# A change to a kernel

A Trainium2 kernel in raw Bass. Each change is traced through the code before it is run; then its result is given, and at the end why.

## The inputs

From the reference program:

~~~python
kernel_name = 'mk_seq_postln_d1_jaxref_r4_906d6c'
~~~

The reference program's inputs, by name, type and shape:

~~~text
L0_attn_x: float32 [8, 512, 256]
L0_attn_W_in: float32 [256, 768]
L0_attn_b_in: float32 [768]
L0_attn_short_w: float32 [768, 3]
L0_attn_short_b: float32 [768]
L0_attn_W1: float32 [3, 64]
L0_attn_b1: float32 [64]
L0_attn_f1: float32 [64]
L0_attn_W2: float32 [64, 64]
L0_attn_b2: float32 [64]
L0_attn_f2: float32 [64]
L0_attn_W3: float32 [64, 256]
L0_attn_b3: float32 [256]
L0_attn_filter_bias: float32 [256]
L0_attn_W_out: float32 [256, 256]
L0_attn_b_out: float32 [256]
L0_ffn_gate_w: float32 [16, 256]
L0_ffn_w1: float32 [16, 128, 256]
L0_ffn_w3: float32 [16, 128, 256]
L0_ffn_w2: float32 [16, 256, 128]
L0_ffn_sw1: float32 [128, 256]
L0_ffn_sw3: float32 [128, 256]
L0_ffn_sw2: float32 [256, 128]
~~~

## The kernel

This version passes the check below. Parts that the changes do not touch are left out, as marked.

~~~python
from contextlib import ExitStack
import numpy as np
import concourse.bass as bass
from concourse import mybir
F32 = mybir.dt.float32
F32R = mybir.dt.float32r
I32 = mybir.dt.int32
U32 = mybir.dt.uint32
ALU = mybir.AluOpType
ACT = mybir.ActivationFunctionType
AXX = mybir.AxisListType.X
P = 128
B, L, D = 8, 512, 256
TT = L // P
DC = D // P
UC = 3 * DC
NF = L // 2 // P
HF = 64
E, TOPK, HID = 16, 4, 128
PARTS = TOPK + 1
NTOK = B * L
ROW = D + 2
UNROLL = 8
AT_H, AT_A, AT_Y = 2, 4, 5
PAIRS = UNROLL // 2
RING = 2 * UNROLL
# ... lines 27 to 33 left out
TFULL = (CUTS[0] * L * TOPK - E * (P - 1)) // P // UNROLL
GTILE = [CUTS[1] * L * TOPK // P // UNROLL * UNROLL]
GTILE.append(NTILE - GTILE[0])
SPARE = NTILE - B * L * TOPK // P
REGION = B * L + P
NROWS = E * REGION + SPARE * P
SEG = NCLASS * E
W13, W2 = E * DC * 2 * HID, E * D
# ... lines 42 to 47 stand in the diff
PI2_HI, PI2_MID, PI2_LO = 6.28125, 0.0019350051879882812, 3.019916050561733e-07
PI_MAX = 3.1415925
def shape_constants():
# ... lines 51 to 83 left out
def after(eng, sem, value):
    if not isinstance(value, int) or value > 0:
        eng.wait_ge(sem, value)
# ... lines 87 to 90 left out
def build(nc, io, out):
    ctx = ExitStack()
    with ctx:
        def sb(name, shape, dt=F32):
            return ctx.enter_context(nc.sbuf_tensor(name, shape, dt))
        def sem(name):
            return ctx.enter_context(nc.semaphore(name))
        rows_d = nc.dram_tensor("expert_rows", [NROWS, ROW], F32, kind="Internal").ap()
        parts_d = nc.dram_tensor("token_parts", [NTOK * PARTS + NPAD, D], F32, kind="Internal").ap()
        w_out = sb("w_out", [P, DC, D])
# ... lines 101 to 106 stand in the diff
        fpar = sb("fpar", [HF, 4])
        bout = sb("bout", [P, D])
        ident = sb("ident", [P, P])
# ... lines 110 to 113 left out
        dest = sb("dest", [P, TT * TOPK], I32)
# ... lines 115 to 131 left out
        row = sb("row", [P, TT, TOPK, ROW])
        x1T = sb("x1T", [P, DC, L])
# ... lines 134 to 146 left out
        aT = sb("aT", [P, L])
# ... lines 148 to 168 left out
        tab_row = bout[0:1, 0:NTILE].bitcast(I32)
        tab_e = sb("tab_e", [1, 2 * AT_Y + NTILE + 2 * UNROLL], I32)
        pad_row = sb("pad_row", [1, E], I32)
# ... lines 172 to 180 stand in the diff
            w_in_lo = ab_("w_in_lo", [P, DC, 3 * D], F32R)
            xT_hi = ab_("xT_hi", [P, DC, L], F32R)
            xT = as_read("xT", [P, DC, L])
            xT_lo = ab_("xT_lo", [P, DC, L], F32R)
            spec = ab_("spec", [P, NF, 2, 2 * D])
            even = ab_("even", [P, NF, 2 * D])
            V = ab_("V", [P, 2, 2 * D])
# ... lines 188 to 218 stand in the diff
                             "ld_ffn", "ld_moe", "ld_route", "ld_dump"))
        ld_xT, ld_xhi, pool_xlo = sem("ld_xT"), sem("ld_xhi"), sem("pool_xlo")
        first_hi, first_lo = sem("first_hi"), sem("first_lo")
        ld_xtok = sem("ld_xtok")
        ln_bn, ln_mv, ln_var, ln_sd, ln_rstd, ln_nmr = (
            sem(n) for n in ("ln_bn", "ln_mv", "ln_var", "ln_sd", "ln_rstd", "ln_nmr"))
        k_mm, k_arg, k_sin, k_filt, k_fwd, k_even, k_sum, zeroed = (
            sem(n) for n in ("k_mm", "k_arg", "k_sin", "k_filt", "k_fwd", "k_even", "k_sum", "zeroed"))
        pe_u, pe_fwd, pe_y, pe_x1T, pe_gate, pe_h, pe_zT, pe_o, pe_sh, pe_rank = (
            sem(n) for n in ("pe_u", "pe_fwd", "pe_y", "pe_x1T", "pe_gate", "pe_h", "pe_zT", "pe_o",
                             "pe_sh", "pe_rank"))
        act_u, act_s, act_even, act_x1T, act_exp, act_silu, act_zT, act_x1, act_row = (
            sem(n) for n in ("act_u", "act_s", "act_even", "act_x1T", "act_exp", "act_silu", "act_zT", "act_x1", "act_row"))
        dve_V, dve_mul, dve_prod, dve_Y, dve_conv, dve_z, dve_y, dve_lg, dve_aT, dve_top, dve_r, dve_acc, dve_slot, dve_row = (
            sem(n) for n in ("dve_V", "dve_mul", "dve_prod", "dve_Y", "dve_conv", "dve_z", "dve_y", "dve_lg", "dve_aT", "dve_top",
                             "dve_r", "dve_acc", "dve_slot", "dve_row"))
        pool_xb, pool_conv, pool_seen, dve_seen = (sem(n) for n in ("pool_xb", "pool_conv", "pool_seen", "dve_seen"))
        act_tap = sem("act_tap")
        scattered = sem("scattered")
        stored = [sem(f"stored{q}") for q in range(2)]
        cut_made, tabled, padded, tab_made, tab_ready = sem("cut_made"), sem("tabled"), sem("padded"), sem("tab_made"), sem("tab_ready")
        ld_xt = [sem(f"ld_xt{q}") for q in range(RING)]
        t_xT, t_h, t_aT, t_y = (sem(n) for n in ("t_xT", "t_h", "t_aT", "t_y"))
# ... lines 242 to 248 stand in the diff
        end_mv, end_var, end_root, end_nmr = (sem(n) for n in ("end_mv", "end_var", "end_root", "end_nmr"))
        end_ld = [sem(f"end_ld{t}") for t in range(TT)]
        pe_sum, act_sum = sem("pe_sum"), sem("act_sum")
        ARG_N, TOP_N, SLOT_N = 7, 2 * TT + 4, 5
        TAB_AT = ((0, 3, 7, 11), (17, 22, 26, 30))
        ZEROED = 8 + UC
        BATCH_ROWS = 16 * TT * TOPK
# ... lines 256 to 288 left out
        def has_next(i):
            return not (isinstance(i, int) and i >= B - 1)
        def two_next(i):
            return not (isinstance(i, int) and i >= B - 2)
        def is_end(i):
            return isinstance(i, int) and i == B - 1
        def has_this(i):
            return not (isinstance(i, int) and i == B)
        def x1_bank(i, c):
            return c if is_end(i) else 6 + c
# ... lines 299 to 305 stand in the diff
                    turn(g, j, q, h, *b)
                    if b:
                        last(*b, 2 * j)
# ... lines 309 to 340 left out
        def _(sp):
# ... lines 342 to 371 left out
            def body(i, q, h):
# ... lines 373 to 376 left out
                if isinstance(i, int) and i == LAST_B + 1:
# ... lines 378 to 381 left out
                    for n in range(NPART):
                        sp.dma_start(w13_lo[:, n * PART:(n + 1) * PART].bitcast(F32).rearrange("p (e c n) -> p e c n", e=k, c=DC),
                                     io["w13"][n * k:(n + 1) * k].rearrange("e (c p) n -> p e c n", p=P)).then_inc(ld_w13[n], 16)
                    sp.wait_ge(pe_fwd, 2 * NF * B)
                    sp.wait_ge(dve_Y, 2 * NF * B)
                    sp.dma_start(w2_lo[:, :].bitcast(F32).rearrange("p (e d) -> p e d", e=E),
                                 io["w2"].rearrange("e h d -> h e d")).then_inc(ld_w2, 16)
                    table_row(0)
                if has_next(i):
                    sp.wait_ge(dve_r, 2 * (i + 1))
# ... lines 392 to 396 left out
            sp.wait_ge(scattered, BATCH_ROWS * CUTS[0])
            sp.wait_ge(tab_ready, 32)
            sp.wait_ge(dve_r, 2 * B)
            first_row, pad_at, calls = [], [], []
            def turn(g, j, q, h, *b):
                if not back(g, j, q, h, 0):
                    return
                if j == 0:
                    if isinstance(g, int) and g == TFULL:
                        sp.wait_ge(scattered, BATCH_ROWS * B)
                        sp.wait_ge(padded, 16 * E)
                        sp.wait_ge(tab_ready, 64)
                    calls.append(g)
                    first_row[:] = load_several(sp, tab_row[0:1, bass.ds(g * UNROLL, UNROLL)], UNROLL,
                                                f"row{len(calls)}", NROWS - P)
                after(sp, t_a, 2 * (g * PAIRS + j + 1) - RING)
                for u in (2 * j, 2 * j + 1):
                    sp.dma_start(xt[:, q * UNROLL + u, :], rows_d[bass.ds(first_row[u], P), :]).then_inc(ld_xt[q * UNROLL + u], 16)
                if isinstance(g, int) and 3 <= g < 3 + SPREAD:
# ... lines 416 to 459 left out
        def _(pool):
# ... lines 461 to 485 left out
            def body(i, q, h):
                if is0(i):
                    pool.dma_start(w13_hi[:, :].rearrange("p (e c n) -> p e c n", e=E, c=DC),
                                   io["w13"].rearrange("e (c p) n -> p e c n", p=P)).then_inc(ld_moe, 16)
                    pool.dma_start(w2_hi[:, :].rearrange("p (e d) -> p e d", e=E),
                                   io["w2"].rearrange("e h d -> h e d")).then_inc(ld_moe, 16)
# ... lines 492 to 499 left out
                if not is0(i):
                    pool.wait_ge(dve_slot, SLOT_N * i)
                    pool.wait_ge(dve_row, 3 * i)
                    late = isinstance(i, int) and i >= B - 1
# ... lines 504 to 506 left out
                    for n in range(TT * TOPK):
                        if late and n % TOPK == 0:
                            pool.wait_ge(act_row, TT * (i - 1) + n // TOPK + 1)
                        scatter(n, 1 - q, row_of(i - 1))
            def scatter(n, q, src):
                pool.indirect_dma_start(
                    out=rows_d, out_offset=bass.IndirectOffsetOnAxis(ap=slot[q][:, n:n + 1], axis=0),
                    in_=src[:, n // TOPK, n % TOPK, :], in_offset=None).then_inc(scattered, 16)
            batches(pool, body, 3, B - 3)
            def turn(g, j, q, h, *b):
                pair = back(g, j, q, h, AT_Y)
                if pair:
                    _, v, q_, _, k = pair
                    pool.wait_ge(t_goes, k + 1)
                    pool.wait_ge(t_yc, k + 1)
                    pool.sem_inc(pool_seen, 1)
                    for u in (2 * v, 2 * v + 1):
                        pool.indirect_dma_start(
                            out=parts_d,
                            out_offset=bass.IndirectOffsetOnAxis(ap=goes[:, q_ * UNROLL + u:q_ * UNROLL + u + 1].bitcast(U32), axis=0),
                            in_=ty[:, u, :], in_offset=None
# ... lines 528 to 544 left out
        def _(pe_e):
            te_ = nc.tensor
            def forward(f, src, done, i=0):
                for s in range(2):
# ... lines 549 to 551 left out
                    for part in range(2):
                        for t in range(2):
                            mm = te_.matmul(ps[:, part * D:(part + 1) * D],
# ... lines 555 to 557 left out
            def project_u(i, pieces=range(UC)):
                for n in pieces:
# ... lines 560 to 570 left out
                    for c in range(DC):
                        for part, (w, x) in enumerate(((w_in_hi, xT_hi), (w_in_lo, xT_hi), (w_in_hi, xT_lo))):
                            mm = te_.matmul(bank[n % 2][:, :], w[:, c, m * P:(m + 1) * P], x[:, c, :],
                                            start=(c == 0 and part == 0), stop=(c == DC - 1 and part == 2))
                    mm.then_inc(pe_u, 1)
            def first_piece(m):
                for part, (w, x) in enumerate(((w_in_hi, xT_hi), (w_in_lo, xT_hi), (w_in_hi, xT_lo))):
                    pe_e.wait_ge(first_lo if part else first_hi, (2 + DC, DC, DC + 1)[part])
                    for c in range(DC):
                        mm = te_.matmul(bank[0][:, :], w[:, c, m * P:(m + 1) * P], x[:, c, :],
                                        start=(c + part == 0), stop=(c == DC - 1 and part == 2))
                mm.then_inc(pe_u, 1)
            def transpose_z(i):
# ... lines 584 to 587 left out
                for t in range(TT):
                    at = t // 2 + (t % 2) * 2 * P
                    for c in range(DC):
                        mm = te_.transpose(bank[zT_bank(i) + t // 2][:, (t % 2) * D + c * P:(t % 2) * D + (c + 1) * P],
# ... lines 592 to 594 left out
            def project_out(i):
                pe_e.wait_ge(dve_y, DC * (i + 1))
                for t in range(TT):
                    for c in range(DC):
                        mm = te_.matmul(bank[4 + t // 2][:, (t % 2) * D:(t % 2 + 1) * D],
# ... lines 600 to 608 left out
            te_.matmul(bank[5][0:HF, :], fw2, h1T, start=True, stop=True).then_inc(k_mm, 1)
# ... lines 610 to 613 left out
            for t in range(TT):
                at = t // 2 + (t % 2) * 2 * P
                mm = te_.matmul(bank[2 + t // 2][:, (t % 2) * D:(t % 2 + 1) * D], h2T[:, at:at + 2 * P - 1:2],
                                fw3, start=True, stop=True)
                if t % 2:
                    mm.then_inc(k_mm, 1)
# ... lines 620 to 630 left out
            def body(i, q, h):
                if has_this(i):
                    pe_e.wait_ge(act_zT, 2 * (i + 1))
                    after(pe_e, dve_aT, i - 1)
                    for f in range(NF):
                        if is0(i):
                            pe_e.wait_ge(k_sum, 2 * (f + 1))
# ... lines 638 to 643 stand in the diff
                        gates(i)
                if has_this(i):
                    after(pe_e, dve_r, 2 * i)
                    for f in range(NF):
                        pe_e.wait_ge(dve_Y, 2 * (NF * i + f + 1))
                        for c in range(DC):
                            for s in range(2):
                                for part in range(2):
                                    mm = te_.matmul(bank[4 + c][:, s * 2 * P:(s + 1) * 2 * P],
                                                    Y[:, f, s, part * D + c * P:part * D + (c + 1) * P],
                                                    inv[:, part * NF + f, s * 2 * P:(s + 1) * 2 * P],
                                                    start=(f + s + part == 0), stop=(f == NF - 1 and s + part == 2))
                            if f == NF - 1:
                                mm.then_inc(pe_y, 1)
                if is_end(i):
                    ranks(i, 6)
                    project_out(i)
# ... lines 661 to 669 stand in the diff
                if has_next(i):
                    transpose_z(i + 1)
                if has_this(i) and not is_end(i):
                    project_out(i)
# ... lines 674 to 679 stand in the diff
                    pe_e.wait_ge(dve_acc, 2 * (i - 1))
                elif has_this(i):
                    pe_e.wait_ge(dve_V, 2 * NF * (i + 1))
                else:
                    pe_e.wait_ge(dve_slot, SLOT_N * (i - 1))
                for c in range(DC):
                    for t in range(TT):
                        mm = te_.transpose(bank[x1_bank(i, c)][:, t * P:(t + 1) * P],
                                           x1[1 - q][:, t, c * P:(c + 1) * P], ident[:, :])
                    mm.then_inc(pe_x1T, 1)
            def gates(i, to=0):
                pe_e.wait_ge(act_x1T, 2 * i)
                if has_next(i):
                    pe_e.wait_ge(act_u, UC * (i + 2))
                    after(pe_e, dve_acc, 2 * (i - 1))
                for t in range(TT):
                    for c in range(DC):
                        mm = te_.matmul(bank[to][:, t * E:(t + 1) * E], x1T[:, c, t * P:(t + 1) * P],
                                        gate[:, c, :], start=(c == 0), stop=(c == DC - 1))
                mm.then_inc(pe_gate, 1)
# ... lines 700 to 713 stand in the diff
            def ranks(i, to):
                pe_e.wait_ge(dve_top, TOP_N * i)
                if has_next(i):
                    pe_e.wait_ge(act_zT, 2 * (i + 2))
                for s in range(TT + 1):
                    at = TT - s
                    mm = te_.matmul(bank[to][:, 0:(TT + 1) * E], (ones if s else tri)[:, :],
                                    maskp[:, at:at + TT + 1, :].rearrange("p t e -> p (t e)"),
                                    start=(s == 0), stop=(s == TT))
                mm.then_inc(pe_rank, 1)
# ... lines 724 to 730 stand in the diff
                te_.matmul(ps, x_hi, w_lo, start=False, stop=False)
                return te_.matmul(ps, x_lo, w_hi, start=False, stop=last)
            expert, calls, summed = [], [], []
            def load_experts(g):
                calls.append(g)
                n = 2 * (PAIRS - AT_H + AT_Y)
                expert[:] = load_several(pe_e, tab_e[0:1, bass.ds(g * UNROLL, n)], n, f"expert{len(calls)}", E - 1)
            def turn(g, j, q, h, *b):
# ... lines 739 to 741 left out
                if pair:
                    _, v, _, _, k = pair
                    if isinstance(k, int) and k == 0:
                        pe_e.wait_ge(dve_slot, SLOT_N * B)
# ... lines 746 to 748 left out
                    for a in range(2):
                        mm = te_.transpose(bank[4 + v % 2][:, a * P:(a + 1) * P], ta[:, v % 2, a, :], ident[:, :])
                    mm.then_inc(t_aT, 1)
                pair = back(g, j, q, h, AT_H)
# ... lines 753 to 760 stand in the diff
                        for c in range(DC):
                            at = bass.ds(e * (DC * 2 * HID) + c * 2 * HID, 2 * HID)
                            mm = products((w13_hi[:, at], w13_lo[:, at]),
# ... lines 764 to 774 stand in the diff
                        for c in range(DC):
                            mm = te_.transpose(bank[j % 2][:, (a * DC + c) * P:(a * DC + c + 1) * P], xt[:, at, c * P:(c + 1) * P],
                                               ident[:, :])
                    mm.then_inc(t_xT, 1)
                pair = back(g, j, q, h, AT_Y)
                if pair:
                    _, v, _, _, k = pair
                    if isinstance(k, int) and k == 0:
                        pe_e.wait_ge(dve_acc, 2 * B)
                    pe_e.wait_ge(t_alo, k + 1)
                    for a in range(2):
                        at = bass.ds(expert[2 * j + a] * D, D)
                        mm = products((w2_hi[:, at], w2_lo[:, at]), (taT_hi[:, v % 2, a, :], taT_lo[:, v % 2, a, :]),
                                      bank[6 + v % 2][:, a * D:(a + 1) * D], True, True)
                    mm.then_inc(t_y, 1)
# ... lines 790 to 792 left out
            def sum_one(b, t):
# ... lines 794 to 802 left out
                for k in range(PARTS):
                    mm = te_.matmul(bank[4 + t // 2][:, 0:D], ident[:, :], part[k], start=(k == 0), stop=(k == PARTS - 1))
                mm.then_inc(pe_sum, 1)
# ... lines 806 to 814 left out
        def _(act):
            sc = nc.scalar
# ... lines 817 to 829 left out
            def short_conv(i, q):
                def first_tap(n):
# ... lines 832 to 840 left out
                    sc.activation(dst, up[n][:, 0:L], ACT.Identity, bias=s_b[:, m:m + 1],
                                  scale=tap(0, m)).then_inc(act_s, 1)
# ... lines 843 to 855 left out
            def x0_taps(i):
# ... lines 857 to 860 left out
                for n in range(VC, UC):
                    act.wait_ge(act_tap, 2 * DC * i + n - VC + 1)
                    sc.activation(up[n][:, 2:], up[n][:, 2:], ACT.Identity, scale=tap(2, ORDER[n])).then_inc(act_tap, 1)
            def store_acc(i, q):
                act.wait_ge(dve_acc, 2 * (i + 1))
                sc.dma_start(parts_d[bass.ds(i * L * PARTS, L * PARTS), :].rearrange("(t p k) d -> p t k d", p=P, k=PARTS)[:, :, TOPK, :],
                             acc[:, :, :]).then_inc(stored[q], 16)
            def copy_zT(i):
                after(act, pe_fwd, 2 * NF * i)
                for h in range(2):
                    act.wait_ge(pe_zT, 2 * i + h + 1)
                    sc.copy(zt[:, 2 * h:2 * h + 2, :].rearrange("p t d -> p (t d)"), bank[zT_bank(i) + h][:, :]).then_inc(act_zT, 1)
            def copy_even(n, f, src, done):
                act.wait_ge(src, 2 * (NF * n + f) + 1)
                after(act, dve_V, 2 * (NF * (n - 1) + f + 1))
                sc.copy(even[:, f, :], bank[SUMS[f][0]][:, :]).then_inc(done, 1)
# ... lines 877 to 881 left out
            def body(i, q, h):
                if has_this(i):
                    copy_even(i, 0, pe_fwd, act_even)
                if not is0(i):
                    act.wait_ge(ln_nmr, i)
                    after(act, dve_acc, 2 * (i - 2))
                    for t in range(TT):
                        sc.activation(x1[1 - q][:, t, :], r[:, t, :], ACT.Identity, bias=nmr[:, t:t + 1],
                                      scale=rstd[:, t:t + 1]).then_inc(act_x1, 1)
                if has_this(i):
                    copy_even(i, 1, pe_fwd, act_even)
                if has_this(i) and not (is0(i) or is1(i)):
# ... lines 894 to 920 stand in the diff
                    fill_rows(i - 1, 1 - q)
# ... lines 922 to 936 stand in the diff
            def turn(g, j, q, h, *b):
                pair = back(g, j, q, h, AT_A)
                if pair:
                    _, v, _, _, k = pair
                    act.wait_ge(t_aT, k + 1)
                    sc.copy(taT_hi[:, v % 2, :, :].rearrange("p a t -> p (a t)"), bank[4 + v % 2][:, 0:2 * P]).then_inc(t_ahi, 1)
                pair = back(g, j, q, h, AT_H)
                if pair:
                    _, v, _, _, k = pair
                    act.wait_ge(t_h, k + 1)
                    sc.activation(tsl[:, v % 2, :, :], bank[2 + v % 2][:, :].rearrange("p (a n) -> p a n", a=2)[:, :, 0:HID],
                                  ACT.Silu).then_inc(t_sl, 1)
                if b and j == 1:
                    copy_sum(b[0], b[1], 1)
                pair = back(g, j, q, h, 0)
                if pair:
# ... lines 953 to 958 stand in the diff
                    sc.copy(goes[:, at:at + 2], xt[:, at:at + 2, D + 1].bitcast(I32)).then_inc(t_goes, 1)
                pair = back(g, j, q, h, AT_Y)
                if pair:
                    g_, v, _, _, k = pair
                    act.wait_ge(t_y, k + 1)
                    for u in (2 * v, 2 * v + 1):
                        after(act, res_out[u], 16 * g_)
                    sc.copy(ty[:, 2 * v:2 * v + 2, :].rearrange("p a d -> p (a d)"), bank[6 + v % 2][:, :]).then_inc(t_yc, 1)
            def copy_sum(b, q, t):
                act.wait_ge(pe_sum, pe_sums(b, t))
                sc.copy(s1[q][:, t, :], bank[4 + t // 2][:, 0:D]).then_inc(act_sum, 1)
            def finish(b, q, h, half):
# ... lines 971 to 973 left out
                for t in range(half * END_HALF, (half + 1) * END_HALF):
                    sc.activation(ob[q][:, t, :], s1[q][:, t, :], ACT.Identity, bias=nmr[:, t:t + 1],
                                  scale=rstd[:, t:t + 1]).then_inc(act_x1, 1)
            def store(b, q):
                act.wait_ge(act_x1, TT * (B + b + 1))
                sc.dma_start(out[bass.ds(b, 1)].rearrange("o (t p) d -> p (o t) d", p=P), ob[q]).then_inc(stored[q], 16)
# ... lines 980 to 988 left out
            def end():
# ... lines 990 to 997 left out
                for n in range(END_HALF):
                    sc.activation(ob[q][:, n, :], s1[q][:, n, :], ACT.Identity, bias=nmr[:, n:n + 1],
                                  scale=rstd[:, n:n + 1]).then_inc(act_x1, 1)
# ... lines 1001 to 1004 left out
                sc.activation(ob[q][:, t, :], s1[q][:, t, :], ACT.Identity, bias=nmr[:, t:t + 1],
                              scale=rstd[:, t:t + 1]).then_inc(act_x1, 1)
            tiles(act, turn, 2, None, last, end)
        @block.vector
        def _(dve):
# ... lines 1010 to 1097 left out
            def product(i, f):
# ... lines 1099 to 1107 left out
                ve.tensor_tensor(prodA[:, :, :], V[:, :, :], spec[:, f, :, :], ALU.mult).then_inc(dve_mul, 1)
                ve.tensor_tensor(split(prodB[:, :, :]), split(V[:, :, :]), split(spec[:, f, :, :])[:, :, ::-1, :],
                                 ALU.mult).then_inc(dve_mul, 1)
# ... lines 1111 to 1118 left out
            def body(i, q, h):
# ... lines 1120 to 1128 left out
                if is_end(i):
                    top(i)
                if has_this(i):
                    after(dve, pe_o, 2 * i)
                    for c in range(DC):
                        dve.wait_ge(pe_y, DC * i + c + 1)
                        dve.wait_ge(pool_conv, 2 * DC * (i + 1))
                        ve.scalar_tensor_tensor(yx[:, c, :].rearrange("p (m s) -> p m s", s=2),
                                                bank[4 + c][:, :].rearrange("p (s m) -> p m s", s=2), f_bias[:, c:c + 1],
                                                x0[q][:, c, :].rearrange("p (m s) -> p m s", s=2),
# ... lines 1139 to 1168 stand in the diff
                    top(i)
                    gated(i)
                residual(i)
                if not is0(i):
                    add_shared(i, q, h)
                norm_scales(i)
                if not is0(i):
                    slots(i, q, h, 6)
                    end_rows(i - 1)
            def low13(n):
                if n % (PART // LOW) == 0:
                    dve.wait_ge(ld_w13[n // (PART // LOW)], 16)
                at = slice(n * LOW, (n + 1) * LOW)
                ve.tensor_tensor(w13_lo[:, at], w13_lo[:, at].bitcast(F32), w13_hi[:, at].bitcast(F32),
                                 ALU.subtract).then_inc(lo_made, 1)
            def low2(n):
                if n == 0:
                    dve.wait_ge(ld_w2, 16)
                at = slice(n * LOW, (n + 1) * LOW)
                ve.tensor_tensor(w2_lo[:, at], w2_lo[:, at].bitcast(F32), w2_hi[:, at].bitcast(F32),
                                 ALU.subtract).then_inc(lo_made, 1)
            def logits(i, at=0):
                lgt = bank[at][:, 0:TT * E].rearrange("p (t e) -> p t e", e=E)
                dve.wait_ge(pe_gate, i)
                ve.tensor_reduce(out=lmax[:, :], in_=lgt, axis=AXX, op=ALU.max).then_inc(dve_lg, 1)
                dve.wait_ge(dve_lg, 2 * i - 1)
                ve.tensor_tensor(lg[:, :, :], lgt, lmax[:, :].unsqueeze(2).broadcast_to([P, TT, E]),
                                 ALU.subtract).then_inc(dve_lg, 1)
            def top(i):
                n0 = TOP_N * (i - 1)
                dve.wait_ge(act_exp, i)
                dve.sem_inc(dve_seen, 1)
                for t in range(TT):
                    ve.max(m8[:, t, :], ex[:, t, :]).then_inc(dve_top, 1)
                dve.wait_ge(dve_top, n0 + TT)
                ve.tensor_reduce(out=den[:, :], in_=m8[:, :, 0:TOPK], axis=AXX, op=ALU.add).then_inc(dve_top, 1)
                for t in range(TT):
                    ve.max_index(i8[:, t, :], m8[:, t, :], ex[:, t, :]).then_inc(dve_top, 1)
                dve.wait_ge(dve_top, n0 + 2 * TT + 1)
                ve.reciprocal(rden[:, :], den[:, :]).then_inc(dve_top, 1)
                ve.tensor_tensor(onehot[:, :, :, :],
                                 eidx[:, :].unsqueeze(1).unsqueeze(1).broadcast_to([P, TT, TOPK, E]),
                                 i8[:, :, 0:TOPK].unsqueeze(3).broadcast_to([P, TT, TOPK, E]),
                                 ALU.is_equal).then_inc(dve_top, 1)
                dve.wait_ge(dve_top, n0 + 2 * TT + 3)
                after(dve, pe_rank, i - 1)
                ve.tensor_reduce(out=maskp[:, TT:2 * TT, :], in_=onehot[:, :, :, :].rearrange("p t k e -> p t e k"),
# ... lines 1216 to 1222 stand in the diff
                    dve.wait_ge(pe_sh, 2 * (i - 1) + a + 1)
                    ve.tensor_tensor(acc[:, 2 * a:2 * a + 2, :], bank[at + a][:, :].rearrange("p (t d) -> p t d", d=D),
                                     x1[1 - q][:, 2 * a:2 * a + 2, :], ALU.add).then_inc(dve_acc, 1)
            def slots(i, q, h, at):
                n0 = SLOT_N * (i - 1)
                rank = bank[at][:, 0:(TT + 1) * E].rearrange("p (t e) -> p t e", e=E)
                dve.wait_ge(pe_rank, i)
                ve.tensor_tensor(slot_e[:, :, :], rank[:, 0:TT, :], base[:, :].unsqueeze(1).broadcast_to([P, TT, E]),
                                 ALU.add).then_inc(dve_slot, 1)
                dve.wait_ge(dve_slot, n0 + 1)
                ve.tensor_tensor(base[:, :], base[:, :], rank[:, TT, :], ALU.add).then_inc(dve_slot, 1)
                ve.tensor_tensor(onehot[:, :, :, :], onehot[:, :, :, :],
                                 slot_e[:, :, :].unsqueeze(2).broadcast_to([P, TT, TOPK, E]), ALU.mult).then_inc(dve_slot, 1)
                dve.wait_ge(dve_slot, n0 + 3)
                ve.tensor_reduce(out=slot_f[:, :], in_=onehot[:, :, :, :].rearrange("p t k e -> p (t k) e"),
                                 axis=AXX, op=ALU.add).then_inc(dve_slot, 1)
                dve.wait_ge(dve_slot, n0 + 4)
                ve.tensor_copy(slot[1 - q][:, :], slot_f[:, :]).then_inc(dve_slot, 1)
                if not isinstance(i, int) and q == 0:
                    ve.tensor_copy(cuts[:, 0:2, :], cuts[:, 2:3, :].broadcast_to([P, 2, E])).then_inc(cut_made, 1)
                    dve.wait_ge(cut_made, 2 * h - 3)
                    dve.wait_ge(dve_slot, n0 + 2)
# ... lines 1245 to 1247 left out
            def residual(i):
                after(dve, act_x1, TT * i)
                dve.wait_ge(pool_xb, i + 1)
                for a in range(2):
                    dve.wait_ge(pe_o, 2 * i + a + 1)
                    ve.tensor_tensor(r[:, 2 * a:2 * a + 2, :].rearrange("p t d -> p (t d)"), bank[4 + a][:, :],
                                     xtok[:, 2 * a:2 * a + 2, :].rearrange("p t d -> p (t d)"), ALU.add).then_inc(dve_r, 1)
                dve.wait_ge(dve_r, 2 * (i + 1))
                for t in range(TT):
                    norm_stats(r, t)
# ... lines 1258 to 1264 stand in the diff
                               ).then_inc(dve_row, 1)
                dve.wait_ge(dve_row, 3 * i + 2)
                ve.tensor_scalar(dest[:, :], dest[:, :], L * PARTS, None, ALU.add).then_inc(dve_row, 1)
# ... lines 1268 to 1304 left out
            def turn(g, j, q, h, *b):
# ... lines 1306 to 1315 left out
                if pair:
                    _, v, q_, _, k = pair
                    dve.wait_ge(t_sl, k + 1)
                    for a in range(2):
                        ve.scalar_tensor_tensor(ta[:, v % 2, a, :], bank[2 + v % 2][:, (2 * a + 1) * HID:(2 * a + 2) * HID],
                                                xt[:, q_ * UNROLL + 2 * v + a, D:D + 1], tsl[:, v % 2, a, :],
                                                ALU.mult, ALU.mult).then_inc(t_a, 1)
                pair = back(g, j, q, h, 0)
                if pair:
                    _, v, _, _, k = pair
                    dve.wait_ge(t_xhi, k + 1)
# ... lines 1327 to 1332 stand in the diff
                else:
                    dve.wait_ge(ld_last[t], 16 * (b + 1))
                dve.wait_ge(act_x1, TT * (B + b - 1))
                n = dve_adds(b, t)
                dst, src = s1[q][:, t, :], yb_end[t] if is_last(b) else yb[t]
                fifth = acc[:, t, :] if is_last(b) else src[:, TOPK * D:PARTS * D]
                ve.tensor_tensor(src[:, 0:2 * D], src[:, 0:2 * D], src[:, 2 * D:4 * D], ALU.add).then_inc(f_add, 1)
                dve.wait_ge(f_add, n + 1)
                ve.tensor_tensor(dst, src[:, 0:D], src[:, D:2 * D], ALU.add).then_inc(f_add, 1)
# ... lines 1342 to 1348 left out
            def norm_end(b):
                dve.wait_ge(f_root, b + 1)
                ve.scalar_tensor_tensor(nmr[:, :], msum[:, :], -0.5, rstd[:, :], ALU.mult, ALU.mult).then_inc(ln_nmr, 1)
            def half_var(half):
# ... lines 1353 to 1359 left out
                ve.tensor_tensor(mdiff[:, at], mdiff[:, at], mdiff[:, at], ALU.mult).then_inc(end_mv, 1)
                dve.wait_ge(end_mv, n + 3)
                ve.tensor_scalar(var[:, at], var[:, at], 1.0 / D, EPS, ALU.mult, ALU.add).then_inc(end_mv, 1)
# ... lines 1363 to 1429 left out
~~~

## The check

Each version is built for the chip and then run in the instruction-level simulator with its race detector on. The run must end, and the outputs must be finite and agree with the reference within bounds. A version can fail by a data race, a semaphore race, a deadlock, NaN or inf, wrong values, a read of memory that it has not written, or a refusal by the build. The simulator fills memory that was never written with NaN and refuses most reads of bytes that still belong to an earlier tile.

## Change 1, to the kernel above

~~~diff
--- before.py
+++ after.py
@@ -42,6 +42,10 @@
 NPART = 4
 PART = W13 // NPART
 LOW = 1024
+PIECE = 512
+LOW_BANKS = (0, 1, 5, 4, 5, 0, 1, 4)
+GAP = 48
+LOW_PE = W13 - len(LOW_BANKS) * PIECE
 NPAD = (E + SPARE) * P
 EPS = 1e-5
 ROUND = 1.5 * 2.0 ** 23
@@ -101,6 +105,10 @@
         gate = sb("gate", [P, DC, E])
         sw13 = sb("sw13", [P, DC, 2 * HID])
         sw2 = sb("sw2", [P, D])
+        def as_read(name, shape, dt=F32):
+            with nc.sbuf_tensor(name, shape, dt) as place:
+                return place
+        end_parts = as_read("end_parts", [P, TT * TOPK * D])
         w13_hi = sb("w13_hi", [P, W13], F32R)
         w2_hi = sb("w2_hi", [P, W2], F32R)
         chan = sb("chan", [P, 5 * UC + DC])
@@ -172,9 +180,6 @@
         with ExitStack() as half:
             def ab_(name, shape, dt=F32):
                 return half.enter_context(nc.sbuf_tensor(name, shape, dt))
-            def as_read(name, shape):
-                with nc.sbuf_tensor(name, shape, F32) as place:
-                    return place
             up = [ab_(f"up{q}", [P, L + 2]) for q in range(UC)]
             w_in_hi = ab_("w_in_hi", [P, DC, 3 * D], F32R)
             w_in = as_read("w_in", [P, DC, 3 * D])
@@ -188,31 +193,35 @@
             x1c = ab_("x1c", [P, DC, L])
             vc = ab_("vc", [P, DC, L])
             zt = ab_("zt", [P, TT, D])
+            x0 = [ab_("x0_0", [P, DC, L])]
             prodA = ab_("prodA", [P, 2, 2 * D])
             prodB = ab_("prodB", [P, 2, 2 * D])
-            x0 = [ab_(f"x0_{q}", [P, DC, L]) for q in range(2)]
+            x0.append(ab_("x0_1", [P, DC, L]))
             Y = ab_("Y", [P, NF, 2, 2 * D])
             mats = ab_("mats", [P, TT + 2 * NF, L])
             fwd, inv = mats[:, 0:TT, :], mats[:, TT:, :]
             yx = ab_("yx", [P, DC, L])
         w13_lo = sb("w13_lo", [P, W13], F32R)
         w2_lo = sb("w2_lo", [P, W2], F32R)
-        xt = sb("xt", [P, RING, ROW])
+        gap = sb("gap", [P, GAP])
+        row_last = sb("row_last", [P, TT, TOPK, ROW])
         goes = sb("goes", [P, RING], I32)
+        aT_last = as_read("aT_last", [P, L])
         ty = sb("ty", [P, UNROLL, D])
         ta = sb("ta", [P, 2, 2, HID])
+        minus = as_read("minus", [P, P], F32R)
         tsl = sb("tsl", [P, 2, 2, HID])
         xtT_hi = sb("xtT_hi", [P, 2, 2, DC, P], F32R)
         xtT_lo = sb("xtT_lo", [P, 2, 2, DC, P], F32R)
         taT_hi = sb("taT_hi", [P, 2, 2, P], F32R)
         taT_lo = sb("taT_lo", [P, 2, 2, P], F32R)
-        row_last = sb("row_last", [P, TT, TOPK, ROW])
+        xt = sb("xt", [P, RING, ROW])
         later = row_last[:, :, :, :].rearrange("p t k r -> p (t k r)")
         ob = [later[:, 0:TT * D].rearrange("p (t d) -> p t d", d=D), xtok[:, :, :]]
         more_parts = later[:, TT * D:(TT + PARTS) * D]
         yb = [early[:, t * PARTS * D:(t + 1) * PARTS * D] for t in range(TT - 1)] + [more_parts]
         s1 = [r, x1[0]]
-        yb_end = [w13_hi[:, t * TOPK * D:(t + 1) * TOPK * D].bitcast(F32) for t in range(TT)]
+        yb_end = [end_parts[:, t * TOPK * D:(t + 1) * TOPK * D] for t in range(TT)]
         bank = [ctx.enter_context(nc.psum_tensor(f"bank{q}", [P, 512], F32)) for q in range(8)]
         ld_net, ld_net2, ld_decay, ld_ident, ld_win, ld_chan, ld_fwd, ld_inv, ld_out, ld_ffn, ld_moe, ld_route, ld_dump = (
             sem(n) for n in ("ld_net", "ld_net2", "ld_decay", "ld_ident", "ld_win", "ld_chan", "ld_fwd", "ld_inv", "ld_out",
@@ -242,7 +251,7 @@
         t_xhi, t_xlo, t_sl, t_a, t_ahi, t_alo, t_yc, t_goes = (
             sem(n) for n in ("t_xhi", "t_xlo", "t_sl", "t_a", "t_ahi", "t_alo", "t_yc", "t_goes"))
         ld_w13 = [sem(f"ld_w13_{n}") for n in range(NPART)]
-        ld_w2, lo_made = sem("ld_w2"), sem("lo_made")
+        ld_w2, lo_made, minus_made, pe_low, act_low = (sem(n) for n in ("ld_w2", "lo_made", "minus_made", "pe_low", "act_low"))
         res_out = [sem(f"res_out{u}") for u in range(UNROLL)]
         ld_last = [sem(f"ld_last{t}") for t in range(TT)]
         f_add, f_root, f_ob, end_stored = (sem(n) for n in ("f_add", "f_root", "f_ob", "end_stored"))
@@ -299,7 +308,15 @@
         def zT_bank(i):
             return 4 if is0(i) else 6
         def row_of(i):
-            return row_last if isinstance(i, int) and i == B - 1 else row
+            return row_last if isinstance(i, int) and i == B - 2 else row
+        def rows_gone(i):
+            return BATCH_ROWS * (B - 2 if is_end(i) else i)
+        def aT_of(i):
+            return aT_last if is_end(i) else aT
+        def h_bank(i):
+            return 6 if is_end(i) else 2
+        def piece(n):
+            return slice(LOW_PE + n * PIECE, LOW_PE + (n + 1) * PIECE)
         def tiles(eng, turn, first, between=None, last=None, end=None):
             def group(g, q, h, *b):
                 for j in range(PAIRS):
@@ -638,6 +655,12 @@
                         forward(f, zt, pe_fwd, i)
                 if has_next(i):
                     project_u(i + 1)
+                if not has_this(i):
+                    pe_e.wait_ge(ld_moe, 32)
+                    pe_e.wait_ge(minus_made, 1)
+                    pe_e.wait_ge(dve_r, 2 * B)
+                    for n in range(3):
+                        low_piece(n)
                 if not is0(i):
                     transpose_x1(i, q)
                     if is_end(i):
@@ -661,9 +684,17 @@
                     shared_in(i)
                 elif not has_this(i):
                     gates(i, 4)
-                    shared_out(i - 1)
                     shared_in(i)
+                    pe_e.wait_ge(act_low, 3)
                     ranks(i, 5)
+                    low_piece(3)
+                    pe_e.wait_ge(dve_slot, SLOT_N * (i - 1) + 2)
+                    low_piece(4)
+                    pe_e.wait_ge(dve_aT, i)
+                    shared_out(i - 1, 6)
+                    for n in range(5, len(LOW_BANKS)):
+                        pe_e.wait_ge(act_low, (1, 2, 4)[n - 5])
+                        low_piece(n)
                 elif not is0(i):
                     gates(i)
                     shared_in(i)
@@ -674,6 +705,11 @@
                 if not is0(i) and has_next(i):
                     shared_out(i)
                     ranks(i, 6)
+            def low_piece(n):
+                at = piece(n)
+                pe_e.wait_ge(ld_w13[at.start // PART], 16)
+                te_.matmul(bank[LOW_BANKS[n]][:, :], ident[:, :], w13_lo[:, at].bitcast(F32), start=True, stop=False)
+                te_.matmul(bank[LOW_BANKS[n]][:, :], minus[:, :], w13_hi[:, at], start=False, stop=True).then_inc(pe_low, 1)
             def transpose_x1(i, q):
                 pe_e.wait_ge(act_x1, TT * i)
                 if is_end(i):
@@ -700,14 +736,14 @@
             def shared_in(i):
                 for n in range(2):
                     for c in range(DC):
-                        mm = te_.matmul(bank[2 + n][:, :], sw13[:, c, n * HID:(n + 1) * HID], x1T[:, c, :],
+                        mm = te_.matmul(bank[h_bank(i - 1) + n][:, :], sw13[:, c, n * HID:(n + 1) * HID], x1T[:, c, :],
                                         start=(c == 0), stop=(c == DC - 1))
                 mm.then_inc(pe_h, 1)
             def shared_out(i, to=0):
                 pe_e.wait_ge(dve_aT, i)
                 pe_e.wait_ge(dve_lg, 2 * i)
                 for t in range(TT):
-                    mm = te_.matmul(bank[to + t // 2][:, (t % 2) * D:(t % 2 + 1) * D], aT[:, t * P:(t + 1) * P],
+                    mm = te_.matmul(bank[to + t // 2][:, (t % 2) * D:(t % 2 + 1) * D], aT_of(i - 1)[:, t * P:(t + 1) * P],
                                     sw2[:, :], start=True, stop=True)
                     if t % 2:
                         mm.then_inc(pe_sh, 1)
@@ -724,7 +760,6 @@
             batches(pe_e, body)
             pe_e.wait_ge(ld_moe, 32)
             pe_e.wait_ge(tab_ready, 32)
-            pe_e.wait_ge(dve_acc, 2 * (B - 1))
             def products(parts, x, ps, first, last):
                 (x_hi, x_lo), (w_hi, w_lo) = x, parts
                 te_.matmul(ps, x_hi, w_hi, start=first, stop=False)
@@ -753,8 +788,8 @@
                 if pair:
                     _, v, _, _, k = pair
                     if isinstance(k, int) and k == 0:
-                        shared_out(B, 6)
-                        pe_e.wait_ge(lo_made, (W13 + W2) // LOW)
+                        pe_e.wait_ge(lo_made, (LOW_PE + W2) // LOW)
+                        pe_e.wait_ge(act_low, len(LOW_BANKS))
                     pe_e.wait_ge(t_xlo, k + 1)
                     for a in range(2):
                         e = expert[2 * (j - AT_H + AT_Y) + a]
@@ -764,11 +799,16 @@
                                           (xtT_hi[:, v % 2, a, c, :], xtT_lo[:, v % 2, a, c, :]),
                                           bank[2 + v % 2][:, a * 2 * HID:(a + 1) * 2 * HID], c == 0, c == DC - 1)
                     mm.then_inc(t_h, 1)
+                    if isinstance(k, int) and k == 0:
+                        pe_e.wait_ge(dve_acc, 2 * (B - 1))
+                        shared_out(B, 6)
                 if b and j == 1:
                     pe_e.wait_ge(t_alo, back(g, j, q, h, AT_Y)[4] + 1)
                     sum_one(b[0], 1)
                 pair = back(g, j, q, h, 0)
                 if pair:
+                    if isinstance(g, int) and g == 0 and j < 2:
+                        pe_e.wait_ge(act_low, 6 + j)
                     for a in range(2):
                         at = q * UNROLL + 2 * j + a
                         pe_e.wait_ge(ld_xt[at], 16 * (h + 1))
@@ -894,27 +934,31 @@
                     store_acc(i - 2, q)
                 if has_next(i):
                     short_conv(i + 1, 1 - q)
-                if not has_this(i):
-                    fill_rows(i - 2, q, range(1, 2))
                 if not is0(i):
                     for c in range(DC):
                         act.wait_ge(pe_x1T, 2 * (i - 1) + c + 1)
                         sc.copy(x1T[:, c, :], bank[x1_bank(i, c)][:, :]).then_inc(act_x1T, 1)
                 if not has_this(i):
-                    silu(i - 2)
-                    fill_rows(i - 2, q, range(2, 3))
+                    copy_low(range(3))
                 if has_next(i):
                     x0_taps(i + 1)
                 if not is0(i):
                     act.wait_ge(dve_lg, 2 * i)
                     sc.activation(ex[:, :, :], lg[:, :, :], ACT.Exp).then_inc(act_exp, 1)
+                if is_end(i):
+                    act.wait_ge(pe_fwd, 2 * NF * B)
+                    act.wait_ge(dve_z, DC * B)
+                    act.wait_ge(dve_y, DC * (B - 1))
+                    fill_rows(i - 1, 1 - q)
+                    act.wait_ge(dve_y, DC * B)
+                    sc.activation(minus[:, :], ident[:, :], ACT.Identity, scale=-1.0).then_inc(minus_made, 1)
                 if not has_this(i):
-                    fill_rows(i - 2, q, range(3, TT))
-                    fill_rows(i - 1, 1 - q)
+                    silu(i - 2)
                 if not is0(i) and not is_end(i):
                     silu(i - 1)
                 if not has_this(i):
-                    store_acc(i - 2, q)
+                    fill_rows(i - 1, 1 - q)
+                    copy_low(range(3, len(LOW_BANKS)))
                 if has_next(i):
                     copy_zT(i + 1)
                 if not is0(i) and has_next(i):
@@ -922,15 +966,18 @@
                 if has_this(i):
                     act.wait_ge(ln_var, i + 1)
                     sc.activation(sd[:, :], var[:, :], ACT.Sqrt).then_inc(ln_sd, 1)
-                if is_end(i):
-                    fill_rows(i - 1, 1 - q, range(1))
             def silu(i):
                 act.wait_ge(pe_h, i + 1)
-                after(act, pe_sh, 2 * i)
-                sc.activation(aT[:, :], bank[2][:, :], ACT.Silu).then_inc(act_silu, 1)
+                if not is_end(i):
+                    after(act, pe_sh, 2 * i)
+                sc.activation(aT_of(i)[:, :], bank[h_bank(i)][:, :], ACT.Silu).then_inc(act_silu, 1)
+            def copy_low(pieces):
+                for n in pieces:
+                    act.wait_ge(pe_low, n + 1)
+                    sc.copy(w13_lo[:, piece(n)], bank[LOW_BANKS[n]][:, :]).then_inc(act_low, 1)
             def fill_rows(i, q, ts=range(TT)):
                 if row_of(i) is row:
-                    after(act, scattered, BATCH_ROWS * i)
+                    after(act, scattered, rows_gone(i))
                 for t in ts:
                     sc.copy(row_of(i)[:, t, :, 0:D], x1[q][:, t:t + 1, :].broadcast_to([P, TOPK, D])).then_inc(act_row, 1)
             batches(act, body)
@@ -953,6 +1000,8 @@
                     g_, v, _, _, k = pair
                     act.wait_ge(t_xT, k + 1)
                     sc.copy(xtT_hi[:, v % 2, :, :, :].rearrange("p a c t -> p (a c t)"), bank[v % 2][:, :]).then_inc(t_xhi, 1)
+                    if isinstance(k, int) and k == 1:
+                        store_acc(B - 2, (B - 2) % 2)
                     for u in (2 * v, 2 * v + 1):
                         after(act, res_out[u], 16 * (g_ - 1))
                     at = q * UNROLL + 2 * v
@@ -1139,30 +1188,26 @@
                                                 ALU.add, ALU.mult).then_inc(dve_y, 1)
                 if is_end(i):
                     slots(i, q, h, 6)
+                    end_rows(i - 1)
                     residual(i)
-                    end_rows(i - 1)
                     norm_scales(i)
                     dve.wait_ge(cut_made, 5)
                     table(0)
                     dve.wait_ge(ld_moe, 32)
                     low13(0)
-                    low13(1)
                     return
                 if not has_this(i):
+                    logits(i, 4)
+                    low13(1)
+                    top(i)
                     gated(i - 1)
-                    low13(2)
-                    logits(i, 4)
-                    low13(3)
-                    top(i)
-                    add_shared(i - 1, 1 - q, h - 1 if q == 0 else h)
                     slots(i, q, h, 5)
                     end_rows(i - 1)
-                    for n in range(4, W13 // LOW):
+                    gated(i)
+                    for n in range(2, LOW_PE // LOW):
                         low13(n)
-                    gated(i)
                     for n in range(W2 // LOW):
                         low2(n)
-                    add_shared(i, q, h, 6)
                     return
                 if not is0(i):
                     logits(i)
@@ -1216,7 +1261,7 @@
                                  axis=AXX, op=ALU.add).then_inc(dve_top, 1)
             def gated(i):
                 dve.wait_ge(act_silu, i)
-                ve.tensor_tensor(aT[:, :], bank[3][:, :], aT[:, :], ALU.mult).then_inc(dve_aT, 1)
+                ve.tensor_tensor(aT_of(i - 1)[:, :], bank[h_bank(i - 1) + 1][:, :], aT_of(i - 1)[:, :], ALU.mult).then_inc(dve_aT, 1)
             def add_shared(i, q, h, at=0):
                 after(dve, stored[q], 16 * h)
                 for a in range(2):
@@ -1258,7 +1303,7 @@
                 norm_var(i)
             def end_rows(i):
                 if row_of(i) is row:
-                    after(dve, scattered, BATCH_ROWS * i)
+                    after(dve, scattered, rows_gone(i))
                 ve.tensor_tensor(row_of(i)[:, :, :, D], m8[:, :, 0:TOPK], rden[:, :].unsqueeze(2).broadcast_to([P, TT, TOPK]),
                                  ALU.mult).then_inc(dve_row, 1)
                 ve.tensor_copy(row_of(i)[:, :, :, D + 1].bitcast(I32), dest[:, :].rearrange("p (t k) -> p t k", k=TOPK)
@@ -1327,6 +1372,9 @@
                     ve.tensor_tensor(xtT_lo[:, v % 2, :, :, :].rearrange("p a c t -> p (a c t)"), bank[v % 2][:, :],
                                      xtT_hi[:, v % 2, :, :, :].rearrange("p a c t -> p (a c t)").bitcast(F32), ALU.subtract
                                      ).then_inc(t_xlo, 1)
+                    if isinstance(k, int) and k in (0, 2):
+                        b = B - 1 + k // 2
+                        add_shared(b, b % 2, b // 2, 6)
             def sum_parts(b, q, t):
                 if is_last(b):
                     dve.wait_ge(end_ld[t], 16)
~~~

### Trace

1. The hunks in order.
- Constants: `PIECE` 512, eight `LOW_BANKS`, `GAP` 48, `LOW_PE` = 8192 - 4096 = 4096.
- SBUF: `end_parts` at the start of `w13_hi`; `x0_0` moved before `prodA`; `gap` and `row_last` placed after `w2_lo`; `xt` last; `aT_last` over `ty`, `minus` over `tsl`.
- New semaphores `minus_made`, `pe_low`, `act_low`.
- `row_of` gives `row_last` to batch 6 instead of 7; `rows_gone`, `aT_of`, `h_bank`, `piece` are added.
- PE: eight low pieces on banks 0, 1, 5, 4, 5, 0, 1, 4; shared output of batch 6 on banks 6/7; new waits in `turn`.
- ACT: `fill_rows(6)` and `minus` in body 7; `copy_low`; `store_acc(6)` in `turn`.
- DVE: fewer `low13` calls, reordered body 8, `add_shared` in `turn`.

2. Split of the low halves. DVE makes `low13(0..3)` = columns 0..4095 and `low2(0..3)`, 8 increments. PE waits `(LOW_PE + W2) // LOW` = 8. Pieces 0..7 cover 4096..8191; `at.start // PART` is 2 for n=0..3 and 3 for n=4..7. Coverage closes. The operands are a fp32 `ident` product of the loaded values and a `minus` product of `w13_hi`, summed in one bank of 512 fp32: legal, and equal to w - hi.

3. PE banks in body 8. Pieces 0..2 use banks 0, 1, 5 after `dve_r` 16, so `project_out(7)` has been read; `logits(7)` read bank 0 earlier on DVE. `gates(8,4)` fills bank 4, and `ranks` waits `dve_top` before `low_piece(3)` reuses it. `ranks(8,5)` waits `act_low` 3; piece 4 waits `dve_slot` 37, after both rank reads. Pieces 5, 6, 7 wait `act_low` 1, 2, 4, which free banks 0, 1, 4. The first two turns wait 6 and 7 for banks 0 and 1. All close.

4. Banks 6/7. `transpose_x1(8)` uses them, and `gates` waits `act_x1T` 16 before `shared_in(8)` overwrites them. `shared_out(7, 6)` waits `dve_aT` 8, after `gated(8)` read bank 7 and `silu` read bank 6. `shared_out(8, 6)` waits `dve_acc` 14. The first `t_y` product waits `dve_acc` 16. Closed.

5. Is there a cycle in the turns? PE k=0 needs `t_xlo` 1, which DVE gives before `add_shared(7)`. That call needs `pe_sh` 13 and 14, both from body 8. ACT at k=1 waits `dve_acc` 14 and stores batch 6 with `stored[0]` as its fourth store, 64. DVE at k=2 runs `add_shared(8)`, which needs `pe_sh` 16 and `stored[0]` 64. PE issues `shared_out(8)` in turn 2, before the k=2 transposes. No cycle.

6. Cycle in body 7? ACT waits `dve_y` 16 after Exp. DVE needs `act_exp` 7 for `top(7)`, already given, then `pe_y`, which hangs on products and earlier copies. No cycle in the printed lines.

7. SBUF overlay, in floats from the start of `up`. The arithmetic fits 32-byte padding: each `up` takes 520, and `V` then ends at 12336, exactly 12288 + `GAP`. From there: `x1c` 12336, `vc` 13360, `zt` 14384, `x0_0` 15408..16431, `prodA` 16432..17455, `prodB` to 18479, `x0_1` 18480..19503, `Y` to 21551. New side: `row_last` has 16 × 258 = 4128 floats, 12336..16463; `goes` to 16479; `aT_last` 16480..16991; `ty` 16480..18527; `ta` to 19039; `minus` 19040..19167. `minus` lies in `x0_1`, and ACT waits `dve_y` 16 before writing it. Closed. `aT_last` lies in `prodA` and is written after `pe_h` 8, long after `dve_Y` of batch 7 was awaited by PE. Closed. `ty` is first written after `t_y` 1, behind `shared_out(8)` on PE. Closed.

8. Is `row_last` free when `fill_rows(6)` runs in ACT body 7? `pe_fwd` 32 frees `zt` and `vc`, `dve_z` 16 frees `x1c`, `dve_y` 14 frees `x0_0`. But `row_last` is 32 floats longer than those four. The t=3 copy writes row 15, 16206..16461, so floats 0..29 of `prodA` are hit. DVE writes `prodA` in `product(7, f)` and reads it to form `Y`. `dve_y` 14 belongs to batch 6, and `pe_fwd` 32 only says the forward products exist. The line that would cover this, `dve_wait dve_y` DC * B, stands after the fill. The only other candidate is `dve_lg` 14 before Exp. Where `logits(7)` sits relative to both products is in left-out lines (1120 to 1128), so that wait cannot be placed. The end batch transposes x1 to banks 0/1 without waiting `dve_V`, so `logits(7)` need not follow the products by data. On the printed waits the access is unordered.

9. `minus` correction: step 8's candidate is the `act.wait_ge(dve_y, DC * B)` line; it precedes only the `minus` write, so it does not help the fill.

10. `row` and `slot` reuse. `end_rows(7)` and `fill_rows(7)` wait `rows_gone(7)` = 6 batches; `row` last held batch 5. The count is right. But `slots(8)` writes `slot[1]`, last read by the indirect DMAs of batch 5. Formerly `end_rows(6)` wrote `row` and so waited `BATCH_ROWS * 6` on DVE before `slots(8)`. Now batch 6 goes to `row_last` with no wait, and body 8 runs `slots(8)` before `end_rows(7)`. DVE's last `scattered` wait before that write is `end_rows(5)`, 5 batches, covering 0..4. The reader of `slot[1]` for batch 5 therefore has no completion wait ahead of the overwrite. The Trainium skill's DMA page says that the completion semaphore is the ordering available. A Pool compute increment placed after those scatters could order their issue, but not their completion.

11. Can the six-batch wait on `scattered` be met by batch 6's increments? Batch 6 scatters may be in flight, so partial counts could mix, as the DMA page warns. The SP line `wait_ge(scattered, BATCH_ROWS * CUTS[0])` is of the same shape, but whether later scatters are in flight there depends on the unprinted `CUTS`; this stays a weaker suspicion.

12. Weighing. Values, banks, counts and cycles close. Two accesses lost or lack their ordering: the tail of `row_last` over `prodA` in body 7, and `slots(8)` over batch 5's offsets in body 8. The first is met earlier; the second follows directly from moving batch 6 to `row_last`. Both are memory races, and the semaphore ambiguity ranks below them. Left-out lines could still order either one. The forecast is a data race.

Verdict before the run: it fails with a data race (chance of passing: 36 in 100).

### Result

The version read memory that it had not written, or went out of bounds.

~~~text
RuntimeError: Attempt to read data for sbuf tensor prodA (id: 78) accessed memory that's potentially conflicting with
  - row_last (line 99, 
~~~

## Trying a fix

Step 8 found this: the tail of `row_last`, written by `fill_rows(6)`, overlays floats 0 to 29 of `prodA`, the tensor named as read, and no `dve_Y` wait separates them. Step 10's lost six-batch wait, which also ordered batch 6's increments (step 11), is mended in `end_rows`.

~~~diff
--- before.py
+++ after.py
@@ -948,4 +948,5 @@
                 if is_end(i):
                     act.wait_ge(pe_fwd, 2 * NF * B)
+                    act.wait_ge(dve_Y, 2 * NF * B)
                     act.wait_ge(dve_z, DC * B)
                     act.wait_ge(dve_y, DC * (B - 1))
@@ -1303,6 +1304,5 @@
                 norm_var(i)
             def end_rows(i):
-                if row_of(i) is row:
-                    after(dve, scattered, rows_gone(i))
+                after(dve, scattered, rows_gone(i))
                 ve.tensor_tensor(row_of(i)[:, :, :, D], m8[:, :, 0:TOPK], rden[:, :].unsqueeze(2).broadcast_to([P, TT, TOPK]),
                                  ALU.mult).then_inc(dve_row, 1)
~~~

`dve_Y` 32 marks the last product of batch 7, so the fill no longer meets a pending read of `prodA`. `end_rows(6)` now waits for six batches, which frees `slot[1]` and holds back batch 6's increments. Both waits ask only for earlier work, so a cycle is unlikely. The counts in left-out lines and a further overlay fault hidden by the early stop are the remaining risks; a pass is more likely than not. Chance of passing: 66 in 100.

The patched version passed the check.

The pass confirms that the two waits suffice for the check; the patched version was not run on a chip. That `dve_Y` 32 follows every read of `prodA` rests on left-out lines. The `end_rows` hunk was not tested alone. By the printed waits both faults are cured, and the new layout stays. Given up is the overlap of the t=0 to 2 copies with the products, although a wait before the t=3 copy would do, and batch 6's wait-free `end_rows`.

## Why change 1 failed

The rule is the check's: it refuses most reads of bytes that another tensor has taken. In the passing kernel before the change, `row_last` stood at the end of the layout and batch 7 used it, while batch 6 went to `row`, away from the product buffers.

A chip would be harmed when the copy lands between product and read: x1 values would enter `Y`. The Trainium skill's page "Trainium Architecture — The Big Picture" calls unsynchronised concurrent access to the same memory a real hazard.

The trace in hindsight. Step 8 found the exact bytes, but step 12 turned them into "The forecast is a data race". It never asked how the check treats a read of bytes that another tensor has taken, although the check says that it "refuses most reads of bytes that still belong to an earlier tile". An overlap of two named tensors can be refused at the read.

Step 8 misquotes the wait, which reads `act.wait_ge(dve_y, DC * B)`. Step 9 gives the line as printed and otherwise changes nothing: step 8 had already said that it stands after the fill.

Step 10 is right about `slots(8)`: on the printed waits it could overwrite batch 5's offsets before those scatters were known to be complete. Its sentence on `rows_gone(7)`, "The count is right", is false, and so is step 12's claim that the counts close: six batches' worth of increments on `scattered` did not prove that batch 5 was done.

Step 11 left its fault weak by looking at `CUTS`. The printed `rows_gone` gives six batches for batch 7, while batch 6's scatters raise the same `scattered`, so on the printed waits they can fill in for batch 5's. Before the change, `end_rows(6)` made that wait when only batches 0 to 5 had been issued. In the patched version it does so again: Pool waits for `dve_row` 21 before it issues batch 6's scatters, so their increments come after those that were counted. The same wait stands before `slots(8)` on DVE. No run reported either of these two faults.

To carry over. When a buffer is laid over dying tensors, add up both sides to the last float and see that the first write is ordered after the last use of every tensor touched, by a wait or by the order of one engine's work where that suffices; under this check such an overlap can surface as a refused read. When one batch moves to another buffer, recheck the slot reuse and semaphore counts that its old wait covered.
